# A change to a kernel

A Trainium2 kernel in raw Bass. Each change is traced through the code before it is run; then its result is given, and at the end why.

## The inputs

From the reference program:

~~~python
kernel_name = 'mk_dlrm_tower_d1_rec_r8_bf24d7'
~~~

The reference program's inputs, by name, type and shape:

~~~text
r_dense_features: float32 [512, 128]
ids: int32 [512, 26]
tbl_0: float32 [1000, 128]
tbl_1: float32 [12500, 128]
tbl_2: float32 [1250, 128]
tbl_3: float32 [1250, 128]
tbl_4: float32 [1250, 128]
tbl_5: float32 [1250, 128]
tbl_6: float32 [1000, 128]
tbl_7: float32 [12500, 128]
tbl_8: float32 [1000, 128]
tbl_9: float32 [1250, 128]
tbl_10: float32 [1000, 128]
tbl_11: float32 [1000, 128]
tbl_12: float32 [12500, 128]
tbl_13: float32 [125000, 128]
tbl_14: float32 [12500, 128]
tbl_15: float32 [1000, 128]
tbl_16: float32 [12500, 128]
tbl_17: float32 [1000, 128]
tbl_18: float32 [12500, 128]
tbl_19: float32 [12500, 128]
tbl_20: float32 [1000, 128]
tbl_21: float32 [1000, 128]
tbl_22: float32 [12500, 128]
tbl_23: float32 [1000, 128]
tbl_24: float32 [1000, 128]
tbl_25: float32 [1250, 128]
W_top1: float32 [607, 512]
b_top1: float32 [512]
W_top2: float32 [512, 256]
b_top2: float32 [256]
W_top3: float32 [256, 1]
~~~

## The kernel

This version passes the check below.

~~~python
from contextlib import ExitStack
import concourse.bass as bass
from concourse import mybir
F32 = mybir.dt.float32
F32R = mybir.dt.float32r
I32 = mybir.dt.int32
ALU = mybir.AluOpType
ACT = mybir.ActivationFunctionType
P = 128
QUAD = 32
SLOTS_PER_BANK = 4
GROUP = P // QUAD
GROUPS_PER_BANK = 4
BLOCK_BANKS = 2
BLOCK = GROUPS_PER_BANK * BLOCK_BANKS
PICK_CHUNKS = 8
MAX_PICKED = 8
def dlrm_tower(nc, dense, ids, pick_ids, pick_tables, tables, w_pairs, w_dense, b1, w2, b2, w3, out):
    B, D = dense.shape
    NG = len(tables)
    NP, V, _ = pick_tables.shape
    PV = V // PICK_CHUNKS
    SLOTS = 1 + NG
    NF = SLOTS + NP
    ND = (NF - 1) // 2
    NW = NF + ND
    KP, KC, H1 = w_pairs.shape
    FC = NF // KC
    H2 = w2.shape[1]
    N1, N2 = H1 // P, H2 // P
    TILES = B // P
    QUARTETS = [list(range(s, min(s + SLOTS_PER_BANK, SLOTS))) for s in range(0, SLOTS, SLOTS_PER_BANK)]
    NQ = len(QUARTETS)
    BLOCKS = P // (GROUP * BLOCK)
    assert D == P and B == 512 and NF % 2 == 1 and NF <= QUAD and KP == FC * ND
    assert V % PICK_CHUNKS == 0 and PV <= P and NP % 2 == 0 and TILES % 2 == 0
    gram_dram = [nc.dram_tensor(f"gram_dram{i}", (NF, NW, P), F32, kind="Internal").ap() for i in range(2)]
    with ExitStack() as ctx:
        def sb(name, shape, dt=F32):
            return ctx.enter_context(nc.sbuf_tensor(name, shape, dt))
        def psum(name, shape):
            return ctx.enter_context(nc.psum_tensor(name, shape, F32))
        def sem(name):
            return ctx.enter_context(nc.semaphore(name))
        table = [sb(f"table{i}", [PV, PICK_CHUNKS, D]) for i in range(2)]
        table_hi = [sb(f"table_hi{i}", [PV, PICK_CHUNKS, D], F32R) for i in range(2)]
        table_lo = [sb(f"table_lo{i}", [PV, PICK_CHUNKS, D], F32R) for i in range(2)]
        wanted = [sb(f"wanted{i}", [PV, B], I32) for i in range(2)]
        row_number = sb("row_number", [PV, PICK_CHUNKS])
        distance = sb("distance", [PV, B])
        row_negated = sb("row_negated", [PV, 1])
        onehot = [sb(f"onehot{i}", [PV, PICK_CHUNKS, B], F32R) for i in range(2)]
        picked_t = sb("picked_t", [P, NP, B])
        ids_sb = sb("ids_sb", [P, TILES, NG], I32)
        rows = [sb(f"rows{i}", [P, SLOTS, D]) for i in range(2)]
        identity = sb("identity", [P, P])
        feat_t = [sb(f"feat_t{i}", [P, P, QUAD]) for i in range(2)]
        dense_t = sb("dense_t", [P, TILES, P])
        gram = [sb(f"gram{i}", [NF, NF, P]) for i in range(2)]
        pairs = [sb(f"pairs{i}", [KP, KC, P]) for i in range(2)]
        w_pairs_sb = sb("w_pairs_sb", [KP, KC, H1])
        w_dense_sb = sb("w_dense_sb", [P, 2, H1])
        w_dense_sum = sb("w_dense_sum", [P, H1])
        w2_sb = sb("w2_sb", [P, N1, H2])
        w3_sb = sb("w3_sb", [P, N2])
        b1_sb = sb("b1_sb", [P, N1])
        b2_sb = sb("b2_sb", [P, N2])
        h1 = sb("h1", [P, N1, P])
        h2 = sb("h2", [P, N2, P])
        y_all = sb("y_all", [1, B])
        transposed_ps = [psum(f"transposed_ps{i}", [P, SLOTS_PER_BANK, P]) for i in range(2)]
        gram_ps = [psum(f"gram_ps{i}", [P, BLOCK_BANKS, 512]) for i in range(2)]
        h1_ps = psum("h1_ps", [P, B])
        h2_ps = psum("h2_ps", [P, B])
        picked_ps = [h1_ps, h2_ps]
        table_loaded = [sem(f"table_loaded{i}") for i in range(2)]
        wanted_loaded = [sem(f"wanted_loaded{i}") for i in range(2)]
        row_number_made = sem("row_number_made")
        hi_made = sem("hi_made")
        lo_made = sem("lo_made")
        onehot_made = sem("onehot_made")
        row_negated_made = sem("row_negated_made")
        distance_made = sem("distance_made")
        last_onehot_made = sem("last_onehot_made")
        picked = sem("picked")
        picked_copied = sem("picked_copied")
        picked_placed = sem("picked_placed")
        ids_loaded = sem("ids_loaded")
        dense_loaded = [sem(f"dense_loaded{i}") for i in range(2)]
        weights_loaded = sem("weights_loaded")
        identity_zeroed = sem("identity_zeroed")
        identity_made = sem("identity_made")
        gathered = [[sem(f"gathered{i}_{f}") for f in range(NG)] for i in range(2)]
        transposed = sem("transposed")
        evacuated = sem("evacuated")
        pads_zeroed = sem("pads_zeroed")
        weights_summed = sem("weights_summed")
        dense_t_made = sem("dense_t_made")
        gram_done = sem("gram_done")
        gram_copied = sem("gram_copied")
        gram_written = [sem(f"gram_written{i}") for i in range(2)]
        repeats_written = [sem(f"repeats_written{i}") for i in range(2)]
        pairs_read = [[sem(f"pairs_read{i}_{c}") for c in range(KC)] for i in range(2)]
        layer1_done = sem("layer1_done")
        layer2_done = sem("layer2_done")
        layer3_done = sem("layer3_done")
        h1_made = sem("h1_made")
        h2_made = sem("h2_made")
        y_made = sem("y_made")
        out_written = sem("out_written")
        def wait_after_first(engine, semaphore, count):
            if not isinstance(count, int) or count > 0:
                engine.wait_ge(semaphore, count)
        block = ctx.enter_context(nc.Block())
        N_WEIGHT_DMAS = 6
        @block.sync
        def _(sp):
            def load_table(kk, i):
                k = 2 * kk + i
                wait_after_first(sp, lo_made, k - 1)
                wait_after_first(sp, last_onehot_made, k - 1)
                sp.dma_start(wanted[i][:], pick_ids[bass.ds(k, 1), :].to_broadcast([PV, B])).then_inc(wanted_loaded[i], 16)
                sp.dma_start(table[i][:], pick_tables[bass.ds(k, 1), :, :].rearrange(
                    "o (p c) d -> p (o c) d", c=PICK_CHUNKS)).then_inc(table_loaded[i], 16)
            def load_dense(t):
                if t > 1:
                    sp.wait_ge(transposed, NQ * (t - 2) + 1)
                sp.dma_start(rows[t % 2][:, 0, :], dense[t * P:(t + 1) * P, :]).then_inc(dense_loaded[t % 2], 16)
            sp.dma_start(ids_sb[:], ids.rearrange("(t p) f -> p t f", p=P)).then_inc(ids_loaded, 16)
            load_table(0, 1)
            load_dense(0)
            load_dense(1)
            with sp.Fori(1, NP // 2) as kk:
                load_table(kk, 0)
                load_table(kk, 1)
            sp.dma_start(w_pairs_sb[:], w_pairs).then_inc(weights_loaded, 16)
            sp.dma_start(w_dense_sb[:], w_dense).then_inc(weights_loaded, 16)
            sp.dma_start(w2_sb[:], w2.rearrange("(c p) n -> p c n", p=P)).then_inc(weights_loaded, 16)
            sp.dma_start(w3_sb[:], w3).then_inc(weights_loaded, 16)
            sp.dma_start(b1_sb[:], b1).then_inc(weights_loaded, 16)
            sp.dma_start(b2_sb[:], b2).then_inc(weights_loaded, 16)
            for t in range(TILES):
                i = t % 2
                if t + 2 < TILES:
                    load_dense(t + 2)
                sp.wait_ge(gram_copied, BLOCKS * (t + 1))
                sp.dma_start(gram_dram[i][:, 0:NF, :], gram[i][:, :, :]).then_inc(gram_written[i], 16)
                sp.wait_ge(gram_written[i], 16 * (t // 2 + 1))
                sp.wait_ge(repeats_written[i], 16 * (t // 2 + 1))
                for c in range(KC):
                    src = bass.AP(tensor=gram_dram[i].tensor, offset=gram_dram[i].offset + (c * FC * (NW + 1) + 1) * P,
                                  ap=[[(NW + 1) * P, FC], [P, ND], [1, P]])
                    sp.dma_start(pairs[i][:, c, :], src).then_inc(pairs_read[i][c], 16)
            sp.wait_ge(y_made, TILES)
            sp.dma_start(out, y_all[:]).then_inc(out_written, 16)
            sp.wait_ge(out_written, 16)
        @block.gpsimd
        def _(pool):
            pool.iota(row_number[:], [[1, PICK_CHUNKS]], base=0, channel_multiplier=PICK_CHUNKS,
                      allow_small_or_imprecise_dtypes=True).then_inc(row_number_made, 1)
            pool.memset(identity[:], 0.0).then_inc(identity_zeroed, 1)
            pool.wait_ge(identity_zeroed, 1)
            pool.affine_select(out=identity[:], in_=identity[:], compare_op=ALU.not_equal, fill=1.0, base=0,
                               pattern=[[-1, P]], channel_multiplier=1).then_inc(identity_made, 1)
            pool.wait_ge(ids_loaded, 16)
            for t in range(TILES):
                for f in range(NG):
                    q = (f + 1) // SLOTS_PER_BANK
                    if t > 1 and (f == 0 or (f + 1) % SLOTS_PER_BANK == 0):
                        pool.wait_ge(transposed, NQ * (t - 2) + q + 1)
                    pool.indirect_dma_start(
                        rows[t % 2][:, f + 1, :], None, tables[f],
                        bass.IndirectOffsetOnAxis(ap=ids_sb[:, t, f:f + 1], axis=0)).then_inc(gathered[t % 2][f], 16)
        @block.tensor
        def _(pe):
            def pick(kk, i):
                k = 2 * kk + i
                wait_after_first(pe, picked_copied, k - 1)
                pe.wait_ge(hi_made, k + 1)
                for c in range(PICK_CHUNKS):
                    if c < PICK_CHUNKS - 1:
                        pe.wait_ge(onehot_made, (PICK_CHUNKS - 1) * k + c + 1)
                    else:
                        pe.wait_ge(last_onehot_made, k + 1)
                    nc.tensor.matmul(picked_ps[i][:], table_hi[i][:, c, :], onehot[i][:, c, :], start=c == 0, stop=False)
                pe.wait_ge(lo_made, k + 1)
                for c in range(PICK_CHUNKS):
                    last = nc.tensor.matmul(picked_ps[i][:], table_lo[i][:, c, :], onehot[i][:, c, :],
                                            start=False, stop=c == PICK_CHUNKS - 1)
                last.then_inc(picked, 1)
            def transpose_quartet(t, q):
                m = NQ * t + q
                if m > 1:
                    pe.wait_ge(evacuated, m - 1)
                for n, slot in enumerate(QUARTETS[q]):
                    if slot == 0:
                        pe.wait_ge(dense_loaded[t % 2], 16 * (t // 2 + 1))
                    else:
                        pe.wait_ge(gathered[t % 2][slot - 1], 16 * (t // 2 + 1))
                    last = nc.tensor.transpose(transposed_ps[m % 2][:, n, :], rows[t % 2][:, slot, :], identity[:])
                last.then_inc(transposed, 1)
            def gram_block(t, k):
                if k == 0:
                    pe.wait_ge(evacuated, NQ * (t + 1))
                    pe.wait_ge(picked_placed, t + 2)
                if BLOCKS * t + k > 1:
                    pe.wait_ge(gram_copied, BLOCKS * t + k - 1)
                for g in range(BLOCK):
                    s = GROUP * (BLOCK * k + g)
                    bank, r = divmod(g, GROUPS_PER_BANK)
                    last = nc.tensor.matmul(
                        gram_ps[k % 2][:, bank, r * GROUP * NF:(r + 1) * GROUP * NF],
                        feat_t[t % 2][:, s:s + GROUP, :], feat_t[t % 2][:, s:s + GROUP, 0:NF], start=True, stop=True)
                last.then_inc(gram_done, 1)
            def layer1(t):
                pe.wait_ge(dense_t_made, t + 1)
                for n in range(N1):
                    cols = slice(n * P, (n + 1) * P)
                    nc.tensor.matmul(h1_ps[:, cols], w_dense_sum[:, cols], dense_t[:, t, :],
                                     start=n == 0, stop=False, skip_group_check=True)
                for c in range(KC):
                    pe.wait_ge(pairs_read[t % 2][c], 16 * (t // 2 + 1))
                    for n in range(N1):
                        cols = slice(n * P, (n + 1) * P)
                        last = nc.tensor.matmul(h1_ps[:, cols], w_pairs_sb[:, c, cols], pairs[t % 2][:, c, :],
                                                start=False, stop=c == KC - 1, skip_group_check=True)
                last.then_inc(layer1_done, 1)
            def layer2(t):
                pe.wait_ge(h1_made, t + 1)
                if t > 0:
                    pe.wait_ge(y_made, t)
                for m in range(N2):
                    for n in range(N1):
                        last = nc.tensor.matmul(h2_ps[:, m * P:(m + 1) * P], w2_sb[:, n, m * P:(m + 1) * P],
                                                h1[:, n, :], start=n == 0, stop=n == N1 - 1)
                last.then_inc(layer2_done, 1)
            def layer3(t):
                pe.wait_ge(h2_made, t + 1)
                for m in range(N2):
                    last = nc.tensor.matmul(h2_ps[0:1, N2 * P:(N2 + 1) * P], w3_sb[:, m:m + 1], h2[:, m, :],
                                            start=m == 0, stop=m == N2 - 1)
                last.then_inc(layer3_done, 1)
            pick(0, 0)
            pick(0, 1)
            with pe.Fori(1, NP // 2 - 1) as kk:
                pick(kk, 0)
                pick(kk, 1)
            pe.wait_ge(identity_made, 1)
            for q in range(NQ):
                transpose_quartet(0, q)
            pick(NP // 2 - 1, 0)
            pick(NP // 2 - 1, 1)
            pe.wait_ge(pads_zeroed, 2)
            for t in range(TILES):
                if t == 2:
                    layer2(0)
                gram_block(t, 0)
                if t == 2:
                    layer3(0)
                gram_block(t, 1)
                if t + 1 < TILES:
                    transpose_quartet(t + 1, 0)
                gram_block(t, 2)
                if t + 1 < TILES:
                    transpose_quartet(t + 1, 1)
                gram_block(t, 3)
                if t + 1 < TILES:
                    transpose_quartet(t + 1, 2)
                if t == 1:
                    pe.wait_ge(weights_loaded, 16 * N_WEIGHT_DMAS)
                    pe.wait_ge(weights_summed, 1)
                if t == 3:
                    layer2(1)
                    layer3(1)
                if t > 0:
                    layer1(t - 1)
                if t + 1 < TILES:
                    for q in range(3, NQ):
                        transpose_quartet(t + 1, q)
            layer2(TILES - 2)
            layer3(TILES - 2)
            layer1(TILES - 1)
            layer2(TILES - 1)
            layer3(TILES - 1)
        @block.vector
        def _(dve):
            def prepare_pick(kk, i):
                k = 2 * kk + i
                wait_after_first(dve, picked, k - 1)
                dve.wait_ge(wanted_loaded[i], 16 * (kk + 1))
                for c in range(PICK_CHUNKS - 1):
                    dve.tensor_scalar(onehot[i][:, c, :], wanted[i][:], row_number[:, c:c + 1], None,
                                      ALU.is_equal).then_inc(onehot_made, 1)
                dve.wait_ge(hi_made, k + 1)
                dve.tensor_tensor(table_lo[i][:], table[i][:], table_hi[i][:].bitcast(F32), ALU.subtract).then_inc(lo_made, 1)
            def place_picked(t, first, end):
                dve.tensor_copy(feat_t[t % 2][:, :, SLOTS + first:SLOTS + end].rearrange("d s f -> d f s"),
                                picked_t[:, first:end, t * P:(t + 1) * P]).then_inc(picked_placed, 1)
            def copy_dense(t):
                dve.wait_ge(evacuated, NQ * t + 1)
                dve.tensor_copy(dense_t[:, t, :], feat_t[t % 2][:, :, 0]).then_inc(dense_t_made, 1)
            for i in range(2):
                dve.memset(feat_t[i][:, :, NF:QUAD], 0.0).then_inc(pads_zeroed, 1)
            dve.wait_ge(row_number_made, 1)
            prepare_pick(0, 0)
            prepare_pick(0, 1)
            with dve.Fori(1, NP // 2) as kk:
                prepare_pick(kk, 0)
                prepare_pick(kk, 1)
            copy_dense(0)
            dve.wait_ge(picked_copied, NP - 2)
            place_picked(0, 0, NP - 2)
            dve.wait_ge(picked_copied, NP)
            place_picked(0, NP - 2, NP)
            dve.wait_ge(weights_loaded, 16 * N_WEIGHT_DMAS)
            dve.tensor_tensor(w_dense_sum[:], w_dense_sb[:, 0, :], w_dense_sb[:, 1, :], ALU.add).then_inc(weights_summed, 1)
            for t in range(1, TILES):
                if t > 1:
                    dve.wait_ge(gram_done, BLOCKS * (t - 1))
                    dve.wait_ge(dense_t_made, t - 1)
                place_picked(t, 0, NP)
                for q, slots in enumerate(QUARTETS):
                    m = NQ * t + q
                    dve.wait_ge(transposed, m + 1)
                    dve.tensor_copy(feat_t[t % 2][:, :, slots[0]:slots[-1] + 1].rearrange("d s f -> d f s"),
                                    transposed_ps[m % 2][:, 0:len(slots), :]).then_inc(evacuated, 1)
                copy_dense(t)
        @block.scalar
        def _(act):
            def high_part(kk, i):
                act.wait_ge(table_loaded[i], 16 * (kk + 1))
                nc.scalar.copy(table_hi[i][:], table[i][:]).then_inc(hi_made, 1)
            def last_onehot(kk, i):
                k = 2 * kk + i
                wait_after_first(act, last_onehot_made, k)
                act.wait_ge(wanted_loaded[i], 16 * (kk + 1))
                nc.scalar.activation(distance[:], wanted[i][:], ACT.Abs, bias=row_negated[:]).then_inc(distance_made, 1)
                act.wait_ge(distance_made, k + 1)
                nc.scalar.activation(onehot[i][:, PICK_CHUNKS - 1, :], distance[:], ACT.Relu, bias=1.0,
                                     scale=-1.0).then_inc(last_onehot_made, 1)
            def copy_picked(k, i):
                act.wait_ge(picked, k + 1)
                nc.scalar.copy(picked_t[:, bass.ds(k, 1), :], picked_ps[i][:]).then_inc(picked_copied, 1)
            def copy_gram(t, k):
                act.wait_ge(gram_done, BLOCKS * t + k + 1)
                ps = gram_ps[k % 2][:, :, 0:GROUPS_PER_BANK * GROUP * NF].rearrange(
                    "p b (r s g) -> p b r s g", r=GROUPS_PER_BANK, s=GROUP)
                to = gram[t % 2][:, :, GROUP * BLOCK * k:GROUP * BLOCK * (k + 1)].rearrange(
                    "f g (b r s) -> f b r s g", b=BLOCK_BANKS, s=GROUP)
                for s in range(GROUP):
                    last = nc.scalar.copy(to[:, :, :, s, :], ps[QUAD * s:QUAD * s + NF, :, :, s, :])
                last.then_inc(gram_copied, 1)
            def relu1(t):
                act.wait_ge(layer1_done, t + 1)
                for n in range(N1):
                    last = nc.scalar.activation(h1[:, n, :], h1_ps[:, n * P:(n + 1) * P], ACT.Relu, bias=b1_sb[:, n:n + 1])
                last.then_inc(h1_made, 1)
            def relu2(t):
                act.wait_ge(layer2_done, t + 1)
                for m in range(N2):
                    last = nc.scalar.activation(h2[:, m, :], h2_ps[:, m * P:(m + 1) * P], ACT.Relu, bias=b2_sb[:, m:m + 1])
                last.then_inc(h2_made, 1)
            def copy_y(t):
                act.wait_ge(layer3_done, t + 1)
                nc.scalar.copy(y_all[:, t * P:(t + 1) * P], h2_ps[0:1, N2 * P:(N2 + 1) * P]).then_inc(y_made, 1)
            act.dma_start(wanted[0][:], pick_ids[0:1, :].to_broadcast([PV, B])).then_inc(wanted_loaded[0], 16)
            act.dma_start(table[0][:], pick_tables[0].rearrange("(p c) d -> p c d", c=PICK_CHUNKS)).then_inc(table_loaded[0], 16)
            act.wait_ge(row_number_made, 1)
            nc.scalar.activation(row_negated[:], row_number[:, PICK_CHUNKS - 1:PICK_CHUNKS], ACT.Copy,
                                 scale=-1.0).then_inc(row_negated_made, 1)
            act.wait_ge(row_negated_made, 1)
            high_part(0, 0)
            last_onehot(0, 0)
            high_part(0, 1)
            last_onehot(0, 1)
            with act.Fori(0, NP // 2 - 2) as kk:
                for i in range(2):
                    copy_picked(2 * kk + i, i)
                    high_part(kk + 1, i)
                    last_onehot(kk + 1, i)
            copy_picked(NP - 4, 0)
            copy_picked(NP - 3, 1)
            high_part(NP // 2 - 1, 0)
            last_onehot(NP // 2 - 1, 0)
            for q, slots in enumerate(QUARTETS):
                act.wait_ge(transposed, q + 1)
                nc.scalar.copy(feat_t[0][:, :, slots[0]:slots[-1] + 1].rearrange("d s f -> d f s"),
                               transposed_ps[q % 2][:, 0:len(slots), :]).then_inc(evacuated, 1)
            high_part(NP // 2 - 1, 1)
            last_onehot(NP // 2 - 1, 1)
            copy_picked(NP - 2, 0)
            copy_picked(NP - 1, 1)
            act.wait_ge(weights_loaded, 16 * N_WEIGHT_DMAS)
            for t in range(TILES):
                if t == 2:
                    relu2(0)
                copy_gram(t, 0)
                if t == 2:
                    copy_y(0)
                for k in range(1, BLOCKS):
                    copy_gram(t, k)
                act.wait_ge(gram_copied, BLOCKS * (t + 1))
                act.dma_start(gram_dram[t % 2][:, NF:NW, :], gram[t % 2][:, 0:ND, :]).then_inc(repeats_written[t % 2], 16)
                if t == 3:
                    relu2(1)
                    copy_y(1)
                if t > 0:
                    relu1(t - 1)
            relu2(TILES - 2)
            copy_y(TILES - 2)
            relu1(TILES - 1)
            relu2(TILES - 1)
            copy_y(TILES - 1)
def kernel(**inputs):
    import numpy as np
    import concourse.bacc as bacc
    from concourse.bass_utils import run_bass_kernel_spmd
    ids = np.asarray(inputs["ids"])
    dense = np.ascontiguousarray(inputs["r_dense_features"])
    B, NS = ids.shape
    D = dense.shape[1]
    NF = NS + 1
    ND = (NF - 1) // 2
    KC = 3
    tables = [np.asarray(inputs[f"tbl_{n}"]) for n in range(NS)]
    picked = [n for n in range(NS) if tables[n].shape[0] == 1000][:MAX_PICKED]
    gathered = [n for n in range(NS) if n not in picked]
    feature = np.array([0] + [n + 1 for n in gathered + picked])
    first, second = np.triu_indices(NF, k=1)
    row_of = np.zeros((NF, NF), np.int64)
    row_of[first, second] = row_of[second, first] = D + np.arange(len(first))
    f = np.arange(NF)[:, None]
    order = row_of[feature[f], feature[(f + 1 + np.arange(ND)[None, :]) % NF]].reshape(KC, -1)
    w1 = np.asarray(inputs["W_top1"])
    arrays = {
        "dense": dense,
        "ids": np.ascontiguousarray(ids[:, gathered]),
        "pick_ids": np.ascontiguousarray(ids[:, picked].T),
        "pick_tables": np.stack([tables[n] for n in picked]),
        "w_pairs": np.ascontiguousarray(w1[order].transpose(1, 0, 2)),
        "w_dense": np.ascontiguousarray(np.stack([w1[:D], w1[D + len(first):]], axis=1)),
        "b1": np.ascontiguousarray(np.asarray(inputs["b_top1"]).reshape(-1, P).T),
        "w2": np.ascontiguousarray(inputs["W_top2"]),
        "b2": np.ascontiguousarray(np.asarray(inputs["b_top2"]).reshape(-1, P).T),
        "w3": np.ascontiguousarray(np.asarray(inputs["W_top3"]).reshape(-1, P).T),
    }
    for n in gathered:
        arrays[f"tbl_{n}"] = np.ascontiguousarray(tables[n])
    nc = bacc.Bacc("TRN2", target_bir_lowering=False, num_devices=1)
    ap = {n: nc.dram_tensor(n, a.shape, mybir.dt.from_np(a.dtype), kind="ExternalInput").ap()
          for n, a in arrays.items()}
    out = nc.dram_tensor("out", (1, B), F32, kind="ExternalOutput").ap()
    dlrm_tower(nc, ap["dense"], ap["ids"], ap["pick_ids"], ap["pick_tables"], [ap[f"tbl_{n}"] for n in gathered],
               ap["w_pairs"], ap["w_dense"], ap["b1"], ap["w2"], ap["b2"], ap["w3"], out)
    result = run_bass_kernel_spmd(nc, [arrays], core_ids=[0])
    return result.results[0]["out"].reshape(B, 1)
~~~

## The check

Each version is built for the chip and then run in the instruction-level simulator with its race detector on. The run must end, and the outputs must be finite and agree with the reference within bounds. A version can fail by a data race, a semaphore race, a deadlock, NaN or inf, wrong values, a read of memory that it has not written, or a refusal by the build. The simulator fills memory that was never written with NaN and refuses most reads of bytes that still belong to an earlier tile.

## Change 1, to the kernel above

~~~diff
--- before.py
+++ after.py
@@ -8,13 +8,12 @@
 ACT = mybir.ActivationFunctionType
 P = 128
 QUAD = 32
+QUADS = P // QUAD
+BLOCKS = 2
 SLOTS_PER_BANK = 4
-GROUP = P // QUAD
-GROUPS_PER_BANK = 4
-BLOCK_BANKS = 2
-BLOCK = GROUPS_PER_BANK * BLOCK_BANKS
+T_BANKS = 3
 PICK_CHUNKS = 8
-MAX_PICKED = 8
+MAX_PICKED = 9
 def dlrm_tower(nc, dense, ids, pick_ids, pick_tables, tables, w_pairs, w_dense, b1, w2, b2, w3, out):
     B, D = dense.shape
     NG = len(tables)
@@ -31,9 +30,11 @@
     TILES = B // P
     QUARTETS = [list(range(s, min(s + SLOTS_PER_BANK, SLOTS))) for s in range(0, SLOTS, SLOTS_PER_BANK)]
     NQ = len(QUARTETS)
-    BLOCKS = P // (GROUP * BLOCK)
-    assert D == P and B == 512 and NF % 2 == 1 and NF <= QUAD and KP == FC * ND
-    assert V % PICK_CHUNKS == 0 and PV <= P and NP % 2 == 0 and TILES % 2 == 0
+    RUN = P // QUADS // BLOCKS
+    LAST = 2 - NP % 2
+    NL = NP - LAST
+    assert D == P and B == 512 and NF % 2 == 1 and NF <= QUAD and KP == FC * ND and RUN * NF <= 512
+    assert V % PICK_CHUNKS == 0 and PV <= P and NL >= 4 and TILES == 4 and N1 % 2 == 0 and N2 == 2
     gram_dram = [nc.dram_tensor(f"gram_dram{i}", (NF, NW, P), F32, kind="Internal").ap() for i in range(2)]
     with ExitStack() as ctx:
         def sb(name, shape, dt=F32):
@@ -65,14 +66,14 @@
         w3_sb = sb("w3_sb", [P, N2])
         b1_sb = sb("b1_sb", [P, N1])
         b2_sb = sb("b2_sb", [P, N2])
-        h1 = sb("h1", [P, N1, P])
-        h2 = sb("h2", [P, N2, P])
+        h1 = [sb(f"h1_{i}", [P, N1, P]) for i in range(2)]
+        h2 = [sb(f"h2_{i}", [P, N2, P]) for i in range(2)]
         y_all = sb("y_all", [1, B])
-        transposed_ps = [psum(f"transposed_ps{i}", [P, SLOTS_PER_BANK, P]) for i in range(2)]
-        gram_ps = [psum(f"gram_ps{i}", [P, BLOCK_BANKS, 512]) for i in range(2)]
-        h1_ps = psum("h1_ps", [P, B])
-        h2_ps = psum("h2_ps", [P, B])
-        picked_ps = [h1_ps, h2_ps]
+        transposed_ps = [psum(f"transposed_ps{i}", [P, SLOTS_PER_BANK, P]) for i in range(T_BANKS)]
+        gram_ps = [psum(f"gram_ps{k}", [P, 512]) for k in range(BLOCKS)]
+        h1_ps = [psum(f"h1_ps{i}", [P, B]) for i in range(2)]
+        h2_ps = psum("h2_ps", [P, 2, N2, P])
+        picked_ps = h1_ps
         table_loaded = [sem(f"table_loaded{i}") for i in range(2)]
         wanted_loaded = [sem(f"wanted_loaded{i}") for i in range(2)]
         row_number_made = sem("row_number_made")
@@ -97,20 +98,27 @@
         weights_summed = sem("weights_summed")
         dense_t_made = sem("dense_t_made")
         gram_done = sem("gram_done")
-        gram_copied = sem("gram_copied")
+        gram_copied_act = sem("gram_copied_act")
+        gram_copied_dve = sem("gram_copied_dve")
         gram_written = [sem(f"gram_written{i}") for i in range(2)]
         repeats_written = [sem(f"repeats_written{i}") for i in range(2)]
         pairs_read = [[sem(f"pairs_read{i}_{c}") for c in range(KC)] for i in range(2)]
         layer1_done = sem("layer1_done")
         layer2_done = sem("layer2_done")
         layer3_done = sem("layer3_done")
-        h1_made = sem("h1_made")
-        h2_made = sem("h2_made")
+        h1_made_act = sem("h1_made_act")
+        h1_made_dve = sem("h1_made_dve")
+        h2_made_act = sem("h2_made_act")
+        h2_made_dve = sem("h2_made_dve")
         y_made = sem("y_made")
         out_written = sem("out_written")
         def wait_after_first(engine, semaphore, count):
             if not isinstance(count, int) or count > 0:
                 engine.wait_ge(semaphore, count)
+        def gram_from(k, j):
+            return gram_ps[k][QUAD * j:QUAD * j + NF, 0:RUN * NF].rearrange("f (r g) -> f g r", g=NF)
+        def gram_to(t, k, j):
+            return gram[t % 2][:, :, QUAD * j + RUN * k:QUAD * j + RUN * (k + 1)]
         block = ctx.enter_context(nc.Block())
         N_WEIGHT_DMAS = 6
         @block.sync
@@ -133,6 +141,8 @@
             with sp.Fori(1, NP // 2) as kk:
                 load_table(kk, 0)
                 load_table(kk, 1)
+            if NP % 2:
+                load_table(NP // 2, 0)
             sp.dma_start(w_pairs_sb[:], w_pairs).then_inc(weights_loaded, 16)
             sp.dma_start(w_dense_sb[:], w_dense).then_inc(weights_loaded, 16)
             sp.dma_start(w2_sb[:], w2.rearrange("(c p) n -> p c n", p=P)).then_inc(weights_loaded, 16)
@@ -143,7 +153,8 @@
                 i = t % 2
                 if t + 2 < TILES:
                     load_dense(t + 2)
-                sp.wait_ge(gram_copied, BLOCKS * (t + 1))
+                sp.wait_ge(gram_copied_act, BLOCKS * (t + 1))
+                sp.wait_ge(gram_copied_dve, BLOCKS * (t + 1))
                 sp.dma_start(gram_dram[i][:, 0:NF, :], gram[i][:, :, :]).then_inc(gram_written[i], 16)
                 sp.wait_ge(gram_written[i], 16 * (t // 2 + 1))
                 sp.wait_ge(repeats_written[i], 16 * (t // 2 + 1))
@@ -190,98 +201,100 @@
                 last.then_inc(picked, 1)
             def transpose_quartet(t, q):
                 m = NQ * t + q
-                if m > 1:
-                    pe.wait_ge(evacuated, m - 1)
+                if m >= T_BANKS:
+                    pe.wait_ge(evacuated, m - T_BANKS + 1)
                 for n, slot in enumerate(QUARTETS[q]):
                     if slot == 0:
                         pe.wait_ge(dense_loaded[t % 2], 16 * (t // 2 + 1))
                     else:
                         pe.wait_ge(gathered[t % 2][slot - 1], 16 * (t // 2 + 1))
-                    last = nc.tensor.transpose(transposed_ps[m % 2][:, n, :], rows[t % 2][:, slot, :], identity[:])
+                    last = nc.tensor.transpose(transposed_ps[m % T_BANKS][:, n, :], rows[t % 2][:, slot, :], identity[:])
                 last.then_inc(transposed, 1)
-            def gram_block(t, k):
-                if k == 0:
-                    pe.wait_ge(evacuated, NQ * (t + 1))
-                    pe.wait_ge(picked_placed, t + 2)
-                if BLOCKS * t + k > 1:
-                    pe.wait_ge(gram_copied, BLOCKS * t + k - 1)
-                for g in range(BLOCK):
-                    s = GROUP * (BLOCK * k + g)
-                    bank, r = divmod(g, GROUPS_PER_BANK)
-                    last = nc.tensor.matmul(
-                        gram_ps[k % 2][:, bank, r * GROUP * NF:(r + 1) * GROUP * NF],
-                        feat_t[t % 2][:, s:s + GROUP, :], feat_t[t % 2][:, s:s + GROUP, 0:NF], start=True, stop=True)
-                last.then_inc(gram_done, 1)
+            def gram_products(t):
+                pe.wait_ge(evacuated, NQ * (t + 1))
+                pe.wait_ge(picked_placed, t + 2)
+                for k in range(BLOCKS):
+                    if t > 0:
+                        pe.wait_ge(gram_copied_act, BLOCKS * (t - 1) + k + 1)
+                        pe.wait_ge(gram_copied_dve, BLOCKS * (t - 1) + k + 1)
+                    for r in range(RUN):
+                        for j in range(QUADS):
+                            sample = QUAD * j + RUN * k + r
+                            last = nc.tensor.matmul(
+                                gram_ps[k][QUAD * j:QUAD * (j + 1), r * NF:(r + 1) * NF],
+                                feat_t[t % 2][:, sample, :], feat_t[t % 2][:, sample, 0:NF],
+                                start=True, stop=True, tile_position=(0, QUAD * j))
+                    last.then_inc(gram_done, 1)
             def layer1(t):
+                if t > 1:
+                    pe.wait_ge(y_made, t - 1)
                 pe.wait_ge(dense_t_made, t + 1)
                 for n in range(N1):
                     cols = slice(n * P, (n + 1) * P)
-                    nc.tensor.matmul(h1_ps[:, cols], w_dense_sum[:, cols], dense_t[:, t, :],
+                    nc.tensor.matmul(h1_ps[t % 2][:, cols], w_dense_sum[:, cols], dense_t[:, t, :],
                                      start=n == 0, stop=False, skip_group_check=True)
                 for c in range(KC):
                     pe.wait_ge(pairs_read[t % 2][c], 16 * (t // 2 + 1))
                     for n in range(N1):
                         cols = slice(n * P, (n + 1) * P)
-                        last = nc.tensor.matmul(h1_ps[:, cols], w_pairs_sb[:, c, cols], pairs[t % 2][:, c, :],
-                                                start=False, stop=c == KC - 1, skip_group_check=True)
+                        last = nc.tensor.matmul(h1_ps[t % 2][:, cols], w_pairs_sb[:, c, cols],
+                                                pairs[t % 2][:, c, :], start=False, stop=c == KC - 1, skip_group_check=True)
                 last.then_inc(layer1_done, 1)
             def layer2(t):
-                pe.wait_ge(h1_made, t + 1)
-                if t > 0:
-                    pe.wait_ge(y_made, t)
-                for m in range(N2):
-                    for n in range(N1):
-                        last = nc.tensor.matmul(h2_ps[:, m * P:(m + 1) * P], w2_sb[:, n, m * P:(m + 1) * P],
-                                                h1[:, n, :], start=n == 0, stop=n == N1 - 1)
+                for n in range(N1):
+                    if n == 0:
+                        pe.wait_ge(h1_made_act, t + 1)
+                    if n == N1 // 2:
+                        pe.wait_ge(h1_made_dve, t + 1)
+                    for m in range(N2):
+                        last = nc.tensor.matmul(h2_ps[:, t % 2, m, :], w2_sb[:, n, m * P:(m + 1) * P], h1[t % 2][:, n, :],
+                                                start=n == 0 and m == 0, stop=n == N1 - 1, skip_group_check=True)
                 last.then_inc(layer2_done, 1)
             def layer3(t):
-                pe.wait_ge(h2_made, t + 1)
+                pe.wait_ge(h2_made_act, t + 1)
+                pe.wait_ge(h2_made_dve, t + 1)
                 for m in range(N2):
-                    last = nc.tensor.matmul(h2_ps[0:1, N2 * P:(N2 + 1) * P], w3_sb[:, m:m + 1], h2[:, m, :],
+                    last = nc.tensor.matmul(h1_ps[t % 2][0:1, 0:P], w3_sb[:, m:m + 1], h2[t % 2][:, m, :],
                                             start=m == 0, stop=m == N2 - 1)
                 last.then_inc(layer3_done, 1)
             pick(0, 0)
             pick(0, 1)
-            with pe.Fori(1, NP // 2 - 1) as kk:
+            with pe.Fori(1, NL // 2) as kk:
                 pick(kk, 0)
                 pick(kk, 1)
             pe.wait_ge(identity_made, 1)
             for q in range(NQ):
                 transpose_quartet(0, q)
-            pick(NP // 2 - 1, 0)
-            pick(NP // 2 - 1, 1)
+            for i in range(LAST):
+                pick(NL // 2, i)
             pe.wait_ge(pads_zeroed, 2)
-            for t in range(TILES):
-                if t == 2:
-                    layer2(0)
-                gram_block(t, 0)
-                if t == 2:
-                    layer3(0)
-                gram_block(t, 1)
-                if t + 1 < TILES:
-                    transpose_quartet(t + 1, 0)
-                gram_block(t, 2)
-                if t + 1 < TILES:
-                    transpose_quartet(t + 1, 1)
-                gram_block(t, 3)
-                if t + 1 < TILES:
-                    transpose_quartet(t + 1, 2)
-                if t == 1:
-                    pe.wait_ge(weights_loaded, 16 * N_WEIGHT_DMAS)
-                    pe.wait_ge(weights_summed, 1)
-                if t == 3:
-                    layer2(1)
-                    layer3(1)
-                if t > 0:
-                    layer1(t - 1)
-                if t + 1 < TILES:
-                    for q in range(3, NQ):
-                        transpose_quartet(t + 1, q)
-            layer2(TILES - 2)
-            layer3(TILES - 2)
-            layer1(TILES - 1)
-            layer2(TILES - 1)
-            layer3(TILES - 1)
+            gram_products(0)
+            for q in range(NQ):
+                transpose_quartet(1, q)
+            gram_products(1)
+            for q in range(NQ - 1):
+                transpose_quartet(2, q)
+            pe.wait_ge(weights_loaded, 16 * N_WEIGHT_DMAS)
+            pe.wait_ge(weights_summed, 1)
+            layer1(0)
+            transpose_quartet(2, NQ - 1)
+            layer2(0)
+            gram_products(2)
+            layer3(0)
+            for q in range(2):
+                transpose_quartet(3, q)
+            layer1(1)
+            for q in range(2, NQ):
+                transpose_quartet(3, q)
+            gram_products(3)
+            layer1(2)
+            layer2(1)
+            layer2(2)
+            layer3(1)
+            layer3(2)
+            layer1(3)
+            layer2(3)
+            layer3(3)
         @block.vector
         def _(dve):
             def prepare_pick(kk, i):
@@ -299,6 +312,26 @@
             def copy_dense(t):
                 dve.wait_ge(evacuated, NQ * t + 1)
                 dve.tensor_copy(dense_t[:, t, :], feat_t[t % 2][:, :, 0]).then_inc(dense_t_made, 1)
+            def evacuate(t, q):
+                m, slots = NQ * t + q, QUARTETS[q]
+                dve.wait_ge(transposed, m + 1)
+                dve.tensor_copy(feat_t[t % 2][:, :, slots[0]:slots[-1] + 1].rearrange("d s f -> d f s"),
+                                transposed_ps[m % T_BANKS][:, 0:len(slots), :]).then_inc(evacuated, 1)
+            def copy_gram(t, k):
+                dve.wait_ge(gram_done, BLOCKS * t + k + 1)
+                for j in range(QUADS // 2, QUADS):
+                    last = dve.tensor_copy(gram_to(t, k, j), gram_from(k, j))
+                last.then_inc(gram_copied_dve, 1)
+            def relu1(t):
+                dve.wait_ge(layer1_done, t + 1)
+                for n in range(N1 // 2, N1):
+                    last = dve.tensor_scalar(h1[t % 2][:, n, :], h1_ps[t % 2][:, n * P:(n + 1) * P],
+                                             b1_sb[:, n:n + 1], 0.0, ALU.add, ALU.max)
+                last.then_inc(h1_made_dve, 1)
+            def relu2(t):
+                dve.wait_ge(layer2_done, t + 1)
+                dve.tensor_scalar(h2[t % 2][:, 1, :], h2_ps[:, t % 2, 1, :], b2_sb[:, 1:2], 0.0,
+                                  ALU.add, ALU.max).then_inc(h2_made_dve, 1)
             for i in range(2):
                 dve.memset(feat_t[i][:, :, NF:QUAD], 0.0).then_inc(pads_zeroed, 1)
             dve.wait_ge(row_number_made, 1)
@@ -307,24 +340,39 @@
             with dve.Fori(1, NP // 2) as kk:
                 prepare_pick(kk, 0)
                 prepare_pick(kk, 1)
+            if NP % 2:
+                prepare_pick(NP // 2, 0)
             copy_dense(0)
-            dve.wait_ge(picked_copied, NP - 2)
-            place_picked(0, 0, NP - 2)
+            dve.wait_ge(picked_copied, NL)
+            place_picked(0, 0, NL)
             dve.wait_ge(picked_copied, NP)
-            place_picked(0, NP - 2, NP)
+            place_picked(0, NL, NP)
+            place_picked(1, 0, NP)
             dve.wait_ge(weights_loaded, 16 * N_WEIGHT_DMAS)
             dve.tensor_tensor(w_dense_sum[:], w_dense_sb[:, 0, :], w_dense_sb[:, 1, :], ALU.add).then_inc(weights_summed, 1)
-            for t in range(1, TILES):
-                if t > 1:
-                    dve.wait_ge(gram_done, BLOCKS * (t - 1))
-                    dve.wait_ge(dense_t_made, t - 1)
-                place_picked(t, 0, NP)
-                for q, slots in enumerate(QUARTETS):
-                    m = NQ * t + q
-                    dve.wait_ge(transposed, m + 1)
-                    dve.tensor_copy(feat_t[t % 2][:, :, slots[0]:slots[-1] + 1].rearrange("d s f -> d f s"),
-                                    transposed_ps[m % 2][:, 0:len(slots), :]).then_inc(evacuated, 1)
-                copy_dense(t)
+            for t in range(TILES - 1):
+                for k in range(BLOCKS):
+                    copy_gram(t, k)
+                for q in range(NQ):
+                    if q == 2 and t == 2:
+                        relu1(1)
+                    if q == NQ - 1 and t == 1:
+                        relu1(0)
+                    evacuate(t + 1, q)
+                copy_dense(t + 1)
+                if t == 1:
+                    relu2(0)
+                if t + 2 < TILES:
+                    dve.wait_ge(gram_done, BLOCKS * (t + 1))
+                    dve.wait_ge(dense_t_made, t + 1)
+                    place_picked(t + 2, 0, NP)
+            for k in range(BLOCKS):
+                copy_gram(TILES - 1, k)
+            relu1(2)
+            relu2(1)
+            relu2(2)
+            relu1(3)
+            relu2(3)
         @block.scalar
         def _(act):
             def high_part(kk, i):
@@ -343,26 +391,26 @@
                 nc.scalar.copy(picked_t[:, bass.ds(k, 1), :], picked_ps[i][:]).then_inc(picked_copied, 1)
             def copy_gram(t, k):
                 act.wait_ge(gram_done, BLOCKS * t + k + 1)
-                ps = gram_ps[k % 2][:, :, 0:GROUPS_PER_BANK * GROUP * NF].rearrange(
-                    "p b (r s g) -> p b r s g", r=GROUPS_PER_BANK, s=GROUP)
-                to = gram[t % 2][:, :, GROUP * BLOCK * k:GROUP * BLOCK * (k + 1)].rearrange(
-                    "f g (b r s) -> f b r s g", b=BLOCK_BANKS, s=GROUP)
-                for s in range(GROUP):
-                    last = nc.scalar.copy(to[:, :, :, s, :], ps[QUAD * s:QUAD * s + NF, :, :, s, :])
-                last.then_inc(gram_copied, 1)
+                for j in range(QUADS // 2):
+                    last = nc.scalar.copy(gram_to(t, k, j), gram_from(k, j))
+                last.then_inc(gram_copied_act, 1)
+            def write_repeats(t):
+                act.wait_ge(gram_copied_act, BLOCKS * (t + 1))
+                act.wait_ge(gram_copied_dve, BLOCKS * (t + 1))
+                act.dma_start(gram_dram[t % 2][:, NF:NW, :], gram[t % 2][:, 0:ND, :]).then_inc(repeats_written[t % 2], 16)
             def relu1(t):
                 act.wait_ge(layer1_done, t + 1)
-                for n in range(N1):
-                    last = nc.scalar.activation(h1[:, n, :], h1_ps[:, n * P:(n + 1) * P], ACT.Relu, bias=b1_sb[:, n:n + 1])
-                last.then_inc(h1_made, 1)
+                for n in range(N1 // 2):
+                    last = nc.scalar.activation(h1[t % 2][:, n, :], h1_ps[t % 2][:, n * P:(n + 1) * P], ACT.Relu,
+                                                bias=b1_sb[:, n:n + 1])
+                last.then_inc(h1_made_act, 1)
             def relu2(t):
                 act.wait_ge(layer2_done, t + 1)
-                for m in range(N2):
-                    last = nc.scalar.activation(h2[:, m, :], h2_ps[:, m * P:(m + 1) * P], ACT.Relu, bias=b2_sb[:, m:m + 1])
-                last.then_inc(h2_made, 1)
+                nc.scalar.activation(h2[t % 2][:, 0, :], h2_ps[:, t % 2, 0, :], ACT.Relu,
+                                     bias=b2_sb[:, 0:1]).then_inc(h2_made_act, 1)
             def copy_y(t):
                 act.wait_ge(layer3_done, t + 1)
-                nc.scalar.copy(y_all[:, t * P:(t + 1) * P], h2_ps[0:1, N2 * P:(N2 + 1) * P]).then_inc(y_made, 1)
+                nc.scalar.copy(y_all[:, t * P:(t + 1) * P], h1_ps[t % 2][0:1, 0:P]).then_inc(y_made, 1)
             act.dma_start(wanted[0][:], pick_ids[0:1, :].to_broadcast([PV, B])).then_inc(wanted_loaded[0], 16)
             act.dma_start(table[0][:], pick_tables[0].rearrange("(p c) d -> p c d", c=PICK_CHUNKS)).then_inc(table_loaded[0], 16)
             act.wait_ge(row_number_made, 1)
@@ -373,44 +421,44 @@
             last_onehot(0, 0)
             high_part(0, 1)
             last_onehot(0, 1)
-            with act.Fori(0, NP // 2 - 2) as kk:
+            with act.Fori(0, NL // 2 - 1) as kk:
                 for i in range(2):
                     copy_picked(2 * kk + i, i)
                     high_part(kk + 1, i)
                     last_onehot(kk + 1, i)
-            copy_picked(NP - 4, 0)
-            copy_picked(NP - 3, 1)
-            high_part(NP // 2 - 1, 0)
-            last_onehot(NP // 2 - 1, 0)
+            copy_picked(NL - 2, 0)
+            high_part(NL // 2, 0)
+            last_onehot(NL // 2, 0)
+            copy_picked(NL - 1, 1)
             for q, slots in enumerate(QUARTETS):
                 act.wait_ge(transposed, q + 1)
                 nc.scalar.copy(feat_t[0][:, :, slots[0]:slots[-1] + 1].rearrange("d s f -> d f s"),
-                               transposed_ps[q % 2][:, 0:len(slots), :]).then_inc(evacuated, 1)
-            high_part(NP // 2 - 1, 1)
-            last_onehot(NP // 2 - 1, 1)
-            copy_picked(NP - 2, 0)
-            copy_picked(NP - 1, 1)
+                               transposed_ps[q % T_BANKS][:, 0:len(slots), :]).then_inc(evacuated, 1)
+            if LAST == 2:
+                high_part(NL // 2, 1)
+                last_onehot(NL // 2, 1)
+            for i in range(LAST):
+                copy_picked(NL + i, i)
             act.wait_ge(weights_loaded, 16 * N_WEIGHT_DMAS)
             for t in range(TILES):
+                copy_gram(t, 0)
+                if t == 3:
+                    copy_y(0)
+                copy_gram(t, 1)
+                write_repeats(t)
+                if t == 1:
+                    relu1(0)
+                    relu2(0)
                 if t == 2:
-                    relu2(0)
-                copy_gram(t, 0)
-                if t == 2:
-                    copy_y(0)
-                for k in range(1, BLOCKS):
-                    copy_gram(t, k)
-                act.wait_ge(gram_copied, BLOCKS * (t + 1))
-                act.dma_start(gram_dram[t % 2][:, NF:NW, :], gram[t % 2][:, 0:ND, :]).then_inc(repeats_written[t % 2], 16)
-                if t == 3:
-                    relu2(1)
-                    copy_y(1)
-                if t > 0:
-                    relu1(t - 1)
-            relu2(TILES - 2)
-            copy_y(TILES - 2)
-            relu1(TILES - 1)
-            relu2(TILES - 1)
-            copy_y(TILES - 1)
+                    relu1(1)
+            relu1(2)
+            relu2(1)
+            relu2(2)
+            copy_y(1)
+            copy_y(2)
+            relu1(3)
+            relu2(3)
+            copy_y(3)
 def kernel(**inputs):
     import numpy as np
     import concourse.bacc as bacc
~~~

### Trace

1. The diff, in order.
- Constants: `QUADS`=4, `BLOCKS`=2, `T_BANKS`=3, `MAX_PICKED` 8→9; `RUN`=16, `LAST`, `NL`; new asserts.
- SBUF: `h1` and `h2` become pairs.
- PSUM: three `transposed_ps`, two `gram_ps`, two `h1_ps`, one `h2_ps` `[P, 2, N2, P]`; `picked_ps = h1_ps`.
- Semaphores: `gram_copied`, `h1_made`, `h2_made` each split into `_act` and `_dve`.
- SP: an odd last table load; two gram waits.
- PE: `gram_products` by column tile; layers 1 to 3 rewritten; new order.
- DVE: takes half of the gram copies and relus, keeps all evacuations after tile 0, and gets an early `place_picked(1, 0, NP)`.
- ACT: the other halves, `write_repeats`, new order.

2. Space. PSUM: 3+2+2+1 = 8 banks. `h2_ps` holds 2·2·128 fp32 = 2 KiB, exactly one bank. With N1=4, each `h1_ps` is one bank. SBUF grows by about 3 KiB for `h1`/`h2` and 2 KiB for `picked_t`, while `rows` shrinks by 1 KiB; the total is about 187 KiB (NF=27, H1=512, H2=256), under the 208 KiB usable. Fits.

3. Pick phase, NP=9: LAST=1, NL=8.
- SP loads k=2..7 in its loop, then k=8 after `lo_made` 7 and `last_onehot_made` 7, which release `table[0]` and `wanted[0]` from k=6.
- PE picks 0..7, transposes tile 0, then picks 8 after `picked_copied` 7, so bank 0 is free.
- ACT copies 0..5 and prepares 2..7 in the loop, copies 6, prepares 8, copies 7, evacuates, copies 8.
- `high_part(4, 0)` follows `picked` 7, so `table_hi[0]` has been read by PE, and by DVE, since that pick waited `lo_made`.
- DVE's `prepare_pick(4, 0)` waits `picked` 7 and `wanted_loaded` 80, the fifth load.

With NP=8 the counts are NL=6, LAST=2, and PE, ACT and DVE still cover k=0..7. No stuck wait.

4. Column tiles. `gram_ps[k][QUAD * j:QUAD * (j + 1), r * NF:(r + 1) * NF]` has M=32, N=27, K=128, and `tile_position=(0, QUAD * j)` equals the output's start partition. 16·27 = 432 columns fit a bank. Every product starts and stops alone, so a bit cleared by a neighbour's `start=True` loses no data. Sample 32j+16k+r lands in the same column through `gram_to`; `"f (r g) -> f g r"` gives 27×16 on both sides. Rows 27..31 of the stationary operand are the zeroed pads.

5. Gram copies. ACT reads j=0,1 and DVE j=2,3 of one bank at once. Is that a collision? The Trainium skill's PSUM page says different quadrants of one bank may be accessed together. PE reuses bank k only after both `gram_copied_act` and `gram_copied_dve` reach 2(t-1)+k+1. Quadrants close this.

6. Transposes, NQ=5. m=3 waits `evacuated` 1; m=5 waits 3; m=19 waits 17. `evacuated` 17 is evacuate(3,1), before DVE's `relu1(1)`, while PE issued `layer1(1)` before m=17. Tile 2: DVE's `relu1(0)` precedes evacuate(2,4), and PE issues `layer1(0)` before that transpose. m=14 needs 12, already reachable. No cycle.

7. `feat_t` reuse. `place_picked(2)` waits `gram_done` 2, `place_picked(3)` waits 4; later evacuations follow on DVE. `picked_placed` goes 2, 3, 4, 5 against waits t+2. `copy_dense(t)` precedes the next overwrite and is waited by `dense_t_made`. Ordered.

8. `gram`, `gram_dram`, `pairs`. Gram products of tile 2 follow `layer1(0)` on PE, which waited all `pairs_read[0]`; SP issued those after both DRAM writes. Tile 3 likewise follows `layer1(1)`. `write_repeats` waits for both copy semaphores, as SP does. The reuse is covered.

9. `h1_ps` reuse. `layer3(t)` writes `h1_ps[t % 2][0:1, 0:P]` after both relu2 halves, themselves after `layer2(t)`, whose waits cover both relu1 halves. `layer1(2)` waits `y_made` 1 and `layer1(3)` waits 2. ACT issues `copy_y(0)` between the tile 3 gram copies, before `layer1(2)` needs it. The tail order also completes: PE's `layer2(2)` needs `h1_made_*` 3, met by relu1(2), which is first on both engines' tails.

10. `layer2` accumulation. `start=n == 0 and m == 0` clears the bank's bits over all four quadrants; the m=1 product then finds clear bits and overwrites, and the rest accumulate. Buffers: `layer2(2)` overwrites slot 0, last read by relu2(0), waited by `layer3(0)`. `layer2(3)` follows `layer3(1)` similarly. Bytes are ordered and values are right.

11. Are relu1's two halves apart in banks? ACT waits `layer1_done` t+1 and reads `h1_ps[t % 2]` columns 0..255; DVE waits the same count and reads 256..511. Same bank, all four quadrants, nothing between them. The PSUM page says reads against reads collide on one bank × quadrant even at disjoint columns. relu2 does the same: ACT reads `h2_ps[:, t % 2, 0, :]`, DVE reads `h2_ps[:, t % 2, 1, :]`. This stays open as a bank conflict from t=0 on.

12. Does PE also write a bank being read? PE issues `layer2(1)` then `layer2(2)`. `layer2_done` 2 releases relu2(1) on both engines, reading `h2_ps[:, 1, ...]`. `layer2(2)` waits only `h1_made_act` 3 and `h1_made_dve` 3, from relu1(2), which precedes relu2(1) on each engine. It then writes `h2_ps[:, 0, ...]`, the same 2 KiB bank and all quadrants. `layer3(1)`, which waits `h2_made_*` 2, comes only after. The replaced layer2 held `pe.wait_ge(y_made, t)`, which kept every `h2_ps` read ahead of the next tile's writes; no equivalent lies between these two groups. So a TensorE write and two readers of one bank are unordered.

13. Remaining operands: `tensor_scalar` with a `[P, 1]` bias, add then max with 0.0, is an ordinary VectorE form. `b1_sb` and `b2_sb` are covered by DVE's `weights_loaded` wait.

14. Weighing. Bytes, counts and deadlock order all close. What remains is bank sharing: ACT with DVE in steps 11, and PE with both in step 12, the stronger one. Disjoint columns make the values correct if only bytes are compared, so a pass stays quite possible. A check that counts PSUM bank conflicts as races would stop it, at the relu reads or at `layer2(2)`. The forecast leans to the bank conflict.

Verdict before the run: it fails with a data race (chance of passing: 46 in 100).

### Result

The version failed with a data race.

~~~text
PsumBankConflict: PSUM bank conflict (core 0): Activation READ(h1_ps0) and the earlier DVE READ(h1_ps0) both use PSUM bank 5, partitions 0-31, and nothing orders them: the earlier instruction is DVE instruction #100 and engine Activation is only synchronized with DVE instructions through #95.
Prior Instruction I-1506 : DVE TensorScalarPtr out=[dt.float32@h1_0_set+384:[[512, 128], [1, 128]]] in=[dt.float32@h1_ps0_set+384:[[512, 128], [1, 128]], dt.float32@b1_sb_set+3:[[4, 128], [1, 1]], 0] op0=AluOpType.add reverse0=False op1=AluOpType.max reverse1=False apply_transpose=False is_tensor_scalar_addr=False is_scalar_tensor_tensor=False is_tensor_tensor_scan=False negate_second_output=False  update:S[h1_made_dve]++1
Current Instruction I-1673 : ACT Activation wait:S[layer1_done]>=1 out=[dt.float32@h1_0_set:[[512, 128], [1, 128]]] in=[dt.float32@h1_ps0_set:[[512, 128], [1, 128]], dt.float32@b1_sb_set:[[4, 128], [1, 1]], 1, 0] func=ActivationFunctionType.Relu 
~~~

## Trying a fix

Step 11 found this: Activation's relu1(0) read of h1_ps0 and DVE #100, after #95, share bank 5, partitions 0-31. Splitting both relus at partition 64 separates the quadrants; layer2 then needs both halves at n=0. Step 12's h2_ps overlap needs layer3(1) ahead of layer2(2).

~~~diff
--- before.py
+++ after.py
@@ -245,5 +245,5 @@
                     if n == 0:
                         pe.wait_ge(h1_made_act, t + 1)
-                    if n == N1 // 2:
+                    if n == 0:
                         pe.wait_ge(h1_made_dve, t + 1)
                     for m in range(N2):
@@ -290,6 +290,6 @@
             layer1(2)
             layer2(1)
+            layer3(1)
             layer2(2)
-            layer3(1)
             layer3(2)
             layer1(3)
@@ -325,12 +325,14 @@
             def relu1(t):
                 dve.wait_ge(layer1_done, t + 1)
-                for n in range(N1 // 2, N1):
-                    last = dve.tensor_scalar(h1[t % 2][:, n, :], h1_ps[t % 2][:, n * P:(n + 1) * P],
-                                             b1_sb[:, n:n + 1], 0.0, ALU.add, ALU.max)
+                for n in range(N1):
+                    last = dve.tensor_scalar(h1[t % 2][P // 2:P, n, :], h1_ps[t % 2][P // 2:P, n * P:(n + 1) * P],
+                                             b1_sb[P // 2:P, n:n + 1], 0.0, ALU.add, ALU.max)
                 last.then_inc(h1_made_dve, 1)
             def relu2(t):
                 dve.wait_ge(layer2_done, t + 1)
-                dve.tensor_scalar(h2[t % 2][:, 1, :], h2_ps[:, t % 2, 1, :], b2_sb[:, 1:2], 0.0,
-                                  ALU.add, ALU.max).then_inc(h2_made_dve, 1)
+                for m in range(N2):
+                    last = dve.tensor_scalar(h2[t % 2][P // 2:P, m, :], h2_ps[P // 2:P, t % 2, m, :],
+                                             b2_sb[P // 2:P, m:m + 1], 0.0, ALU.add, ALU.max)
+                last.then_inc(h2_made_dve, 1)
             for i in range(2):
                 dve.memset(feat_t[i][:, :, NF:QUAD], 0.0).then_inc(pads_zeroed, 1)
@@ -401,12 +403,14 @@
             def relu1(t):
                 act.wait_ge(layer1_done, t + 1)
-                for n in range(N1 // 2):
-                    last = nc.scalar.activation(h1[t % 2][:, n, :], h1_ps[t % 2][:, n * P:(n + 1) * P], ACT.Relu,
-                                                bias=b1_sb[:, n:n + 1])
+                for n in range(N1):
+                    last = nc.scalar.activation(h1[t % 2][0:P // 2, n, :], h1_ps[t % 2][0:P // 2, n * P:(n + 1) * P], ACT.Relu,
+                                                bias=b1_sb[0:P // 2, n:n + 1])
                 last.then_inc(h1_made_act, 1)
             def relu2(t):
                 act.wait_ge(layer2_done, t + 1)
-                nc.scalar.activation(h2[t % 2][:, 0, :], h2_ps[:, t % 2, 0, :], ACT.Relu,
-                                     bias=b2_sb[:, 0:1]).then_inc(h2_made_act, 1)
+                for m in range(N2):
+                    last = nc.scalar.activation(h2[t % 2][0:P // 2, m, :], h2_ps[0:P // 2, t % 2, m, :], ACT.Relu,
+                                                bias=b2_sb[0:P // 2, m:m + 1])
+                last.then_inc(h2_made_act, 1)
             def copy_y(t):
                 act.wait_ge(layer3_done, t + 1)
~~~

ACT reads quadrants 0 and 1, DVE quadrants 2 and 3, as the gram copies already do. Each semaphore still rises once per tile. layer3(1) waits for both halves of relu2(1), whose inputs exist by then, so layer2(2) writes a quiet bank without a cycle. Space is unchanged. What remains is a fault after relu1(0) that the first stop hid; none is seen in the later reuse of banks and buffers, so a pass is likely. Chance of passing: 89 in 100.

The patched version passed the check.

The pass confirms that splitting both relus at partition 64, with the `layer3(1)` swap, satisfies the checker; the patched version was not run on a chip. It cures the relu conflict and keeps both engines at work. Each engine now issues all four `relu1` and both `relu2` instructions of a tile over half of the partitions, as many as ACT alone issued over all of them before change 1, so the split by columns is given up. It gives up `layer2` starting before DVE's half is made, and `layer2(2)` overlapping `relu2(1)`. No run tested the swap alone, and none stopped at step 12.

## Why change 1 failed

The deciding rule is the message's bank conflict rule and also the Trainium skill's PSUM page: a ScalarE read with a VectorE read on one bank × quadrant raises `PSUM_COLLISION`, with mostly wrong data, disjoint columns included. A run on a chip would therefore be harmed whenever the two reads overlap, which the shared release by `layer1_done` makes likely (not run). Before the change, ACT alone read `h1_ps` and `h2_ps` in its relus.

The trace in hindsight. Step 11 decided it. Step 14 calls PE against both readers (step 12) "the stronger one"; the run stopped at step 11's pair, at tile 0. Step 9's "first on both engines' tails" is false for DVE, where `copy_gram(TILES - 1, k)` precedes `relu1(2)`; the order still completes. Step 4's "Rows 27..31 of the stationary operand" are its columns, since `feat_t[t % 2][:, sample, :]` has the feature slots in the free dimension. Steps 2, 4 and 6 rest on NF=27 and NQ=5, and step 3 on NP=9 or 8. The message's strides confirm N1=4.

Step 12's second conflict was not reached by the failing run, and the patched version removes it by order. The patched version keeps step 5's quadrant split of the gram copies and passed, so that doubt is settled for the checker.

To carry over. When elementwise work on a matmul result is split between ScalarE and VectorE, check that the two halves lie in different PSUM banks or quadrants, or that a semaphore orders them; disjoint columns of one bank × quadrant, and reads on both sides, still collide when they overlap in time. The same check is due between either engine and a TensorE write.
